# A change to a kernel

A Trainium2 kernel in raw Bass. Each change is traced through the code before it is run; then its result is given, and at the end why.

## The inputs

From the reference program:

~~~python
kernel_name = 'mk_sandwich_d2_jaxref_r4_273b7a'
~~~

The reference program's inputs, by name, type and shape:

~~~text
L0_attn_x: float32 [8, 512, 256]
L0_attn_qkv_w: float32 [256, 768]
L0_attn_qkv_b: float32 [768]
L0_attn_rq_w: float32 [256, 64]
L0_attn_rq_b: float32 [64]
L0_attn_rkv_w: float32 [256, 128]
L0_attn_rkv_b: float32 [128]
L0_attn_rout_w: float32 [64, 256]
L0_attn_rout_b: float32 [256]
L0_attn_out_w: float32 [256, 256]
L0_attn_out_b: float32 [256]
L0_attn_gl_w: float32 [16, 1]
L0_attn_gr_w: float32 [16, 1]
L0_ffn_W1: float32 [1024, 256]
L0_ffn_b1: float32 [1024]
L0_ffn_W2: float32 [256, 1024]
L0_ffn_b2: float32 [256]
L1_attn_W_r: float32 [256, 256]
L1_attn_W_k: float32 [256, 256]
L1_attn_W_v: float32 [256, 256]
L1_attn_W_w: float32 [256, 256]
L1_attn_W_o: float32 [256, 256]
L1_attn_u: float32 [16, 16]
L1_attn_tm_r: float32 [256]
L1_attn_tm_k: float32 [256]
L1_attn_tm_v: float32 [256]
L1_attn_tm_w: float32 [256]
L1_attn_ln_w: float32 [16]
L1_attn_ln_b: float32 [16]
L1_ffn_input_ids: int32 [2, 128]
L1_ffn_gate_w: float32 [16, 256]
L1_ffn_gate_b: float32 [16]
L1_ffn_w13: float32 [16, 256, 256]
L1_ffn_w2: float32 [16, 256, 128]
L1_ffn_w13_s: float32 [256, 256]
L1_ffn_w2_s: float32 [256, 128]
~~~

## The kernel

This version passes the check below. Parts that the changes do not touch are left out, as marked.

~~~python
from contextlib import ExitStack
import concourse.bass as bass
from concourse import mybir
F32 = mybir.dt.float32
F32R = mybir.dt.float32r
BF16 = mybir.dt.bfloat16
ALU = mybir.AluOpType
ACT = mybir.ActivationFunctionType
X = mybir.AxisListType.X
P = 128
B, S, D = 8, 512, 256
NT, NK = S // P, D // P
H, HD = 16, 16
LH, LD, NLAT = 4, 64, 64
CHUNK = S // NLAT
FF = 1024
NF = FF // P
NE, TOPK, INTER = 16, 4, 128
ROUTE_SCALE = 2.5
EPS = 1e-5
NEG = -1e30
# ... lines 22 to 27 stand in the diff
    lat_ps=2, lat_sub=2, lat_exp=2, lat_turned=NT, lat_probs=NT, lat_out=1, lat_normed=1, lat_nt=1, lat_nt_sb=1,
    remote_ps=1, remote=1, remote_gr=1,
    stack_q=NPAIR, stack_k=NPAIR, stq_sb=NPAIR, stk_sb=NPAIR, scores=NPAIR * NT, negmax=NPAIR * NT,
# ... lines 31 to 38 stand in the diff
N_LOC = NPAIR * NT
STEPS_A = (["norm1", "turn1", "q", "k", "v", "lat_scores", "lat_turn0", "lat_turn1", "lat_out", "lat_nt", "remote", "scores0"]
           + [f"local{n}" for n in range(N_LOC + 1)] + ["gate", "mix", "out", "resid1", "norm2", "turn2"]
           + [f"ffn{f}" for f in range(NF + 2)] + ["ffn_y", "ffn_tok", "resid2"])
STEPS_HEAD = (["rnorm", "rturn", "rmix0", "rmix1", "rmix2", "rmix3", "rproj0", "rproj1", "rproj2", "rproj3", "rbonus", "rspread"]
              + [f"scan{n}" for n in range(N_SCAN + 2)])
STEPS_TAIL = ["o_tok", "o_var", "wait0", "wait1", "wait2", "wait3", "wait4", "wait5", "o_norm", "o_back", "o_out", "rresid"]
ORDER = dict(
    tensor="aararaarrrrrararaaraararrararararararararararararararaaraarraarararaaararararaararaarraararrraararaaaaaaaaaarraaarrrrrrrrr",
    vector="araararrraraaaarrrraararrrarararararararararararararaararaarraaraararaararararaaararaararrraaarraraarrrrraaaaarraaaarararr",
    scalar="aaarrararrrrarraaararaaarrrrararaararraarraararraaraarraaraararraaraaararraararaaaarrraaarrrraaaraaraaaaaaaaaaarrrrrrrrrrr",
    gpsimd="aarrarrrrrraaraaaaraaraaaaaaaaaaarrrarrrrrrarrrrraaaaaaaaaaaraaaaaaaaarrrrrrrrrrrrrraarrraarraaaaaaaaaaaaarrarrarrrrrrrrra",
)
# ... lines 52 to 62 left out
def batches_woven(eng, order, attention_ffn, rwkv_head, rwkv_tail):
    weave(order, [(STEPS_A, attention_ffn(0))], [])
    with eng.Fori(1, B) as b:
        weave(order, [(STEPS_A, attention_ffn(b))], [(STEPS_HEAD, rwkv_head(b - 1)), (STEPS_TAIL, rwkv_tail(b - 1))])
    weave(order, [], [(STEPS_HEAD, rwkv_head(B - 1)), (STEPS_TAIL, rwkv_tail(B - 1))])
def program(nc, t, out):
    x3 = nc.dram_tensor("x_after_rwkv", (B, S, D), F32, kind="Internal").ap()
# ... lines 70 to 73 left out
        self.eng, self.sem, self.per, self.n, self.base = eng, sem, per, 0, 0
    def start(self, b):
        self.base, self.n = b * self.per, 0
    def link(self, ins, tick=None):
# ... lines 78 to 84 left out
def mid_token_layers(nc, t, x3):
    with ExitStack() as ctx:
        def sb(name, shape, dt=F32):
            return ctx.enter_context(nc.sbuf_tensor(name, shape, dt))
        bank = [ctx.enter_context(nc.psum_tensor(f"bank{i}", [P, 512], F32)) for i in range(8)]
        sem = {n: ctx.enter_context(nc.semaphore(n)) for n in PER}
        loaded = ctx.enter_context(nc.semaphore("loaded"))
        const_ready = ctx.enter_context(nc.semaphore("const_ready"))
        tern_sum = ctx.enter_context(nc.semaphore("tern_sum"))
        tern_tot = ctx.enter_context(nc.semaphore("tern_tot"))
        setup_own = ctx.enter_context(nc.semaphore("setup_own"))
        s_zero = ctx.enter_context(nc.semaphore("s_zero"))
        act_own = ctx.enter_context(nc.semaphore("act_own"))
        ident = sb("ident", [P, P])
        ident_b = sb("ident_b", [P, P], BF16)
# ... lines 100 to 106 stand in the diff
        lmask = sb("lmask", [P, NT, LH * NLAT], BF16)
        wmask = sb("wmask", [P, 2, 2 * P], BF16)
        row_loc = sb("row_loc", [P, NT, H])
        row_lat = sb("row_lat", [P, NT, LH])
        wqkv = sb("wqkv", [P, NK, 3 * D])
        qkb = sb("qkb", [P, 4])
        wrq = sb("wrq", [P, NK, LD])
        rqb = sb("rqb", [LD, 1])
        wrkv = sb("wrkv", [P, NK, 2 * LD])
        rkb = sb("rkb", [LD, 1])
        rvb = sb("rvb", [LD, LD])
        wrout = sb("wrout", [LD, D])
        wout = sb("wout", [P, NK, D])
# ... lines 120 to 122 left out
        glr = sb("glr", [P, 2, HD])
# ... lines 124 to 135 left out
        xT = sb("xT", [P, NK, S])
# ... lines 137 to 140 left out
        hiT = sb("hiT", [P, 4, S], F32R)
        loT = sb("loT", [P, 4, S], F32R)
        work = sb("work", [P, 12, S])
        stq = sb("stq", [P, 2, S], F32R)
        stk = sb("stk", [P, 2, 2, S], F32R)
        rsum = sb("rsum", [P, NT, H])
        rinv = sb("rinv", [P, NT, H])
        nmx = sb("nmx", [P, N_LOC, 2])
        small = sb("small", [P, 6, 64])
        pt = sb("pt", [P, 2, 512])
        probs = sb("probs", [P, 4, 512])
        v_tok = sb("v_tok", [P, NT, D])
        poolx = sb("poolx", [P, 2, NK, NLAT])
        rk_bd = sb("rk_bd", [LD, LH, NLAT])
        rv_sb = sb("rv_sb", [LD, LD])
        x_b = sb("x_b", [P, NT, D])
# ... lines 157 to 165 stand in the diff
        xn, y_tok = work[:, 10:12, :], work[:, 0:2, :]
        r_xn = r_work[:, 0:2, :]
        as_tiles = lambda a: a.rearrange("p a (c d) -> p (a c) d", d=D)
        heads = lambda a: a.rearrange("p a (h d) -> p (a h) d", d=HD)
        A0, A1, A2, A3, A4, R0, R1, R2 = bank
        RB = (R0, R1, R2)
        def row_of(n):
            return 4 * (n % 4) + n % HD // 4
        def p_slot(n):
            i = n % 8
            return p_buf[:, i, :] if i < 4 else r_work[:, (0, 1, 4, 5)[i - 4], :]
        def at(b, name, k):
            return b * PER[name] + k
        raw = work[:, :, :].rearrange("p a s -> p (a s)")
        n_load = [0]
        block = ctx.enter_context(nc.Block())
        def bc(ap, *shape):
            return ap.broadcast_to(shape)
        @block.sync
        def _(sp):
            def load(dst, src):
                n_load[0] += 1
                sp.dma_start(dst, src).then_inc(loaded, 16)
            load(ident[:], t["c_ident"])
            load(blockones[:], t["c_blockones"])
            load(ones, t["c_ones"])
            load(parmask[:], t["c_parmask"])
            load(lhmask[:], t["c_lhmask"])
            load(row_loc[:], t["c_rowloc"])
            load(row_lat[:], t["c_rowlat"])
            load(mhalf[:], t["c_mhalf"])
            load(wqkv[:], t["wqkv"].rearrange("(k p) n -> p k n", p=P))
            load(qkb[:], t["qkb"])
            load(wrq[:], t["wrq"].rearrange("(k p) n -> p k n", p=P))
            load(rqb[:], t["rqb"])
            load(wrkv[:], t["wrkv"].rearrange("(k p) n -> p k n", p=P))
            load(rkb[:], t["rkb"])
            load(rvb[:], t["rvb"].partition_broadcast(LD))
            load(wrout[:], t["wrout"])
            load(wout[:], t["wout"].rearrange("(k p) n -> p k n", p=P))
            load(vb[:], t["vb"].partition_broadcast(P))
            load(routb[:], t["routb"].partition_broadcast(P))
            load(outb[:], t["outb"].partition_broadcast(P))
            load(glr[:, 0, :], t["gl"].partition_broadcast(P))
            load(glr[:, 1, :], t["gr"].partition_broadcast(P))
            load(b1[:], t["b1"])
            load(b2[:], t["b2"])
            load(wrk[:, 1:5], t["wrk"][1:5].rearrange("w (k p) n -> p w k n", p=P))
            load(r_work[:, 0, :], t["wrk"][0].rearrange("(k p) n -> p k n", p=P))
            load(tm[:], t["tm"])
            load(u_c[:], t["u"])
# ... lines 217 to 225 stand in the diff
            rows = lambda ap: ap.rearrange("o (t p) d -> p (o t) d", p=P)
            def next_x(b):
                sp.wait_ge(sem["x_free"], at(b, "x_free", 1))
                sp.dma_start(x_new[:], rows(t["x"][bass.ds(b + 1, 1)])).then_inc(sem["x_in"], 16)
            def store(b):
# ... lines 231 to 241 stand in the diff
        def _(ve):
            V = nc.vector
            own = Own(ve, setup_own, 0)
            ve.wait_ge(loaded, 16 * n_load[0])
            V.tensor_copy(ident_b[:], ident[:])
            own.link(V.memset(sel_sum[:].rearrange("p a m -> p (a m)"), 0.0))
            own.link(V.tensor_copy(headones[:].rearrange("p (j h) -> p j h", h=8),
                                   bc(blockones[:].rearrange("p (h j) -> p j h", j=HD)[:, 0:1, :], P, HD, 8)))
            for a in range(4):
                V.tensor_copy(sel_sum[:, a, 8 * a:8 * a + 8], headones[:, 0:8])
            for k in range(NK):
# ... lines 253 to 259 stand in the diff
            V.tensor_scalar(qkb[:, 0:2], qkb[:, 0:2], 0.25, None, ALU.mult)
            V.tensor_scalar(wqkv[:, :, 0:D], wqkv[:, :, 0:D], 0.25, None, ALU.mult)
            for i in range(2):
                V.tensor_reduce(small[:, i, 0:1], raw[:, 2048 * i:2048 * i + 2048], X, ALU.add,
                                apply_absolute_value=True).then_inc(tern_sum, 1)
            ve.wait_ge(tern_tot, 1)
            for i in range(2):
                own.link(V.tensor_scalar(small[:, i, 1:2], bank[0][:, i:i + 1], 1.0 / (FF * D), 1e-8, ALU.mult, ALU.max))
                own.link(V.tensor_scalar(small[:, i, 2:3], small[:, i, 1:2], 0.5, None, ALU.mult))
                own.link(V.tensor_scalar(small[:, i, 3:4], small[:, i, 1:2], -0.5, None, ALU.mult))
                w = raw[:, 2048 * i:2048 * i + 2048]
                neg = hiT[:].rearrange("p a s -> p (a s)")
                dst = (w1t, w2t)[i][:].rearrange("p a s -> p (a s)")
                own.link(V.tensor_scalar(neg, w, small[:, i, 3:4], None, ALU.is_lt))
                own.link(V.scalar_tensor_tensor(dst, w, small[:, i, 2:3], neg.bitcast(F32), ALU.is_gt, ALU.subtract))
            V.memset(r_xT[:, :, 0:1], 0.0).then_inc(const_ready, 1)
            def stats(b, own, side, n, src):
# ... lines 277 to 282 left out
                V.tensor_scalar(vare[:, side], mv[:, side, :, 1], EPS, None, ALU.add).then_inc(sem[("var", "r_var")[side]], 1)
                rs = ("rstd", "r_rstd")[side]
                ve.wait_ge(sem[rs], at(b, rs, n))
            def normalize(side, dst, src, name):
                for i in range(NT):
                    ins = V.tensor_scalar(as_tiles(dst)[:, i, :], src(i), mv[:, side, i, 0:1], rstd[:, side, i:i + 1],
                                          ALU.subtract, ALU.mult)
# ... lines 290 to 292 left out
            def attention_ffn(b):
# ... lines 294 to 300 left out
                own.link(V.tensor_reduce(poolx[:, 0], xT[:].rearrange("p k (l c) -> p k l c", c=CHUNK), X, ALU.add))
                V.tensor_scalar(poolx[:, 1], poolx[:, 0], 1.0 / CHUNK, None, ALU.mult).then_inc(sem["pooled"], 1)
                yield "turn1"
                def low(hi, lo, i, src):
                    ve.wait_ge(sem[hi], at(b, hi, i % 2 + 1))
                    V.scalar_tensor_tensor(loT[:, i, :], src[:], qkb[:, i:i + 1], hiT[:, i, :].bitcast(F32),
                                           ALU.add, ALU.subtract).then_inc(sem[lo], 1)
# ... lines 308 to 310 left out
                def v_out(i, src):
                    ve.wait_ge(sem["v_ps"], at(b, "v_ps", i + 1))
                    V.tensor_tensor(v_tok[:, 2 * i:2 * i + 2, :], src[:].rearrange("p (a d) -> p a d", a=2),
                                    bc(vb[:].unsqueeze(1), P, 2, D), ALU.add).then_inc(sem["v_sb"], 1)
# ... lines 315 to 320 left out
                for h in range(LH):
                    V.tensor_scalar(rk_bd[:, h, :], A4[0:LD, 0:NLAT], rkb[:, 0:1], lhmask[:, h:h + 1], ALU.add, ALU.mult)
                V.tensor_tensor(rv_sb[:], A4[0:NLAT, NLAT:NLAT + LD], rvb[:], ALU.add).then_inc(sem["rk_sb"], 1)
                yield "v"
                lsub, lexp = work[:, 0:2, :], work[:, 2:4, :]
                for i, src in enumerate((A0, A1)):
# ... lines 327 to 329 left out
                    V.tensor_tensor(lsub[:, i, :].rearrange("p (a l) -> p a l", l=NLAT), ps,
                                    bc(small[:, 0, 8 * i:8 * i + 8].unsqueeze(2), P, 8, NLAT), ALU.subtract
# ... lines 332 to 334 left out
                own.link(V.tensor_reduce(small[:, 1, 0:16], lexp.rearrange("p a (h l) -> p (a h) l", l=NLAT), X, ALU.add))
                own.link(V.reciprocal(small[:, 2, 0:16], small[:, 1, 0:16]))
                own.link(V.tensor_tensor(small[:, 3, 0:16], small[:, 2, 0:16], row_lat[:].rearrange("p a h -> p (a h)"), ALU.mult))
# ... lines 338 to 340 left out
                V.tensor_tensor(work[:, 4, 0:256].rearrange("p (a d) -> p a d", d=16), A4[:, 0:256].rearrange("p (a d) -> p a d", d=16),
                                bc(small[:, 3, 0:16].unsqueeze(2), P, 16, 16), ALU.mult).then_inc(sem["lat_normed"], 1)
                yield "lat_out"
                yield "lat_nt"
                def stack_k(p):
                    ve.wait_ge(sem["stack_k"], at(b, "stack_k", p + 1))
                    for par in range(2):
                        ins = V.tensor_scalar(stk[:, p % 2, par, :], A4[:], parmask[:, par:par + 1], None, ALU.mult)
# ... lines 349 to 356 left out
                for i, src in enumerate((A2, A3)):
                    ins = V.tensor_tensor(rem[:, i, :].rearrange("p (a d) -> p a d", a=2), src[:].rearrange("p (a d) -> p a d", a=2),
                                          bc(routb[:].unsqueeze(1), P, 2, D), ALU.add)
# ... lines 360 to 379 left out
                own.link(V.tensor_tensor(rinv[:], rinv[:], row_loc[:], ALU.mult))
                loc, c1 = work[:, 0:2, :], work[:, 2:4, :]
                V.tensor_tensor(heads(loc), heads(loc_raw), bc(rinv[:].rearrange("p a h -> p (a h)").unsqueeze(2), P, 64, HD), ALU.mult
                                ).then_inc(sem["loc"], 1)
                ve.wait_ge(sem["loc"], at(b, "loc", 1))
                own.link(V.tensor_tensor(heads(c1), heads(loc), bc(glr[:, 0, :].unsqueeze(1), P, 64, HD), ALU.mult))
                ve.wait_ge(sem["remote_gr"], at(b, "remote_gr", 1))
                own.link(V.tensor_tensor(c1, c1, work[:, 10:12, :], ALU.add))
                V.tensor_reduce(small[:, 4, :], heads(c1), X, ALU.add).then_inc(sem["gate_z"], 1)
                yield "gate"
                ve.wait_ge(sem["gate_e"], at(b, "gate_e", 1))
                own.link(V.tensor_scalar(small[:, 5, :], small[:, 5, :], 1.0, None, ALU.add))
                own.link(V.reciprocal(small[:, 5, :], small[:, 5, :]))
                ve.wait_ge(sem["diff"], at(b, "diff", 1))
                own.link(V.tensor_tensor(heads(c1), heads(work[:, 4:6, :]), bc(small[:, 5, :].unsqueeze(2), P, 64, HD), ALU.mult))
                V.tensor_tensor(c1, c1, rem, ALU.add).then_inc(sem["mixed"], 1)
                yield "mix"
                ve.wait_ge(sem["out_ps"], at(b, "out_ps", 1))
                yt = as_tiles(y_tok)
                for i, src in enumerate((A2, A3)):
                    ins = V.tensor_tensor(yt[:, 2 * i:2 * i + 2, :], src[:].rearrange("p (a d) -> p a d", a=2),
                                          bc(outb[:].unsqueeze(1), P, 2, D), ALU.add)
# ... lines 402 to 407 left out
                V.tensor_tensor(x_tok[:], x_new[:], as_tiles(xn), ALU.add).then_inc(sem["x_free"], 1)
# ... lines 409 to 414 left out
                for k, src in enumerate((A0, A1)):
                    ins = V.tensor_tensor(loT[:, k, :], src[:], hiT[:, k, :].bitcast(F32), ALU.subtract)
                ins.then_inc(sem["f_lo"], 1)
                yield "turn2"
                for f in range(NF + 2):
                    if f < NF:
                        ve.wait_ge(sem["g_hi"], at(b, "g_hi", f + 1))
                        V.tensor_tensor(stk[:, 0, f % 2, :], work[:, f % 2, :], stq[:, f % 2, :].bitcast(F32), ALU.subtract
# ... lines 423 to 430 left out
                V.tensor_tensor(x_tok[:], x_tok[:], as_tiles(xn), ALU.add).then_inc(sem["a_final"], 1)
                own.end()
                yield "resid2"
            def rwkv_head(b):
                own = Own(ve, sem["own_b"], PER["own_b"])
                own.start(b)
                ve.wait_ge(sem["a_final"], at(b, "a_final", 1))
                stats(b, own, 1, 1, lambda i: x_tok[:, i, :])
                normalize(1, r_xn, lambda i: x_tok[:, i, :], "r_normed")
                yield "rnorm"
                ve.wait_ge(sem["r_xt"], at(b, "r_xt", 2))
                dx = r_work[:, 0:2, :]
                own.link(V.tensor_tensor(dx, r_xT[:, :, 1:S + 1], r_xT[:, :, 0:S], ALU.subtract))
                yield "rturn"
                for w in range(4):
                    for k in range(NK):
# ... lines 447 to 457 stand in the diff
                ve.wait_ge(sem["dec"], at(b, "dec", 2))
                V.tensor_scalar(dec, dec, 0.9999000049998333, None, ALU.mult).then_inc(sem["decay"], 1)
                ve.wait_ge(sem["r_f"], at(b, "r_f", 2))
                V.tensor_tensor(r_work[:, 10:12, :], rf, ek, ALU.mult).then_inc(sem["rb"], 1)
                yield "rproj3"
# ... lines 463 to 476 stand in the diff
                    if n + 1 < N_SCAN:
                        kv(n + 1)
                    if n < N_SCAN:
# ... lines 480 to 486 stand in the diff
                        ve.wait_ge(sem["summed"], at(b, "summed", 4 * g + 4))
                        ve.wait_ge(sem["bonus"], at(b, "bonus", 1))
                        V.tensor_tensor(o_f[:, g, :], o_f[:, g, :], R2[:], ALU.add).then_inc(sem["o_sb"], 1)
                    if n == N_SCAN + 1:
                        own.end()
                    yield f"scan{n}"
            def rwkv_tail(b):
                own = Own(ve, sem["own_c"], PER["own_c"])
                own.start(b)
                rf = r_work[:, 8:10, :]
                ve.wait_ge(sem["o_tok"], at(b, "o_tok", 1))
                od, osq, on = r_work[:, 4:6, :], r_work[:, 6:8, :], r_work[:, 2:4, :]
                by_head = lambda ap: ap.rearrange("p (x j h) -> p x h j", j=HD, h=8)
                for i, src in enumerate((R0, R1)):
                    ins = V.tensor_reduce(r_small[:, 0, 32 * i:32 * i + 32].rearrange("p (x h) -> p x h", h=8), by_head(src[:]), X, ALU.add)
                own.link(ins)
                own.link(V.tensor_scalar(r_small[:, 1, :], r_small[:, 0, :], 1.0 / HD, None, ALU.mult))
                for i, src in enumerate((R0, R1)):
                    ins = V.tensor_tensor(od[:, i, :].rearrange("p (x h j) -> p x h j", h=8, j=HD), by_head(src[:]),
                                          bc(r_small[:, 1, 32 * i:32 * i + 32].rearrange("p (x h) -> p x h", h=8).unsqueeze(3), P, 4, 8, HD),
                                          ALU.subtract)
                ins.then_inc(sem["o_diff"], 1)
                yield "o_tok"
                ve.wait_ge(sem["o_sq"], at(b, "o_sq", 1))
                own.link(V.tensor_reduce(r_small[:, 2, :], heads(osq), X, ALU.add))
                V.tensor_scalar(r_small[:, 3, :], r_small[:, 2, :], 1.0 / HD, EPS, ALU.mult, ALU.add).then_inc(sem["o_var"], 1)
# ... lines 513 to 516 left out
                V.tensor_tensor(heads(on), heads(od), bc(r_small[:, 4, :].unsqueeze(2), P, 64, HD), ALU.mult).then_inc(sem["o_norm"], 1)
                yield "o_norm"
                ve.wait_ge(sem["o_aff"], at(b, "o_aff", 2))
                V.tensor_tensor(r_work[:, 6:8, :], r_work[:, 4:6, :], rf, ALU.mult).then_inc(sem["y_in"], 1)
# ... lines 521 to 526 left out
                V.tensor_tensor(x_b[:], x_b[:], as_tiles(r_xn), ALU.add).then_inc(sem["x_final"], 1)
# ... lines 528 to 531 left out
        def _(gp):
            G = nc.gpsimd
            gp.wait_ge(tern_tot, 1)
            G.memset(s_buf[:, :, 0:1], 0.0).then_inc(s_zero, 1)
            gp.wait_ge(const_ready, 1)
            def root(b, side, n):
                v, r = (("var", "rstd"), ("r_var", "r_rstd"))[side]
                gp.wait_ge(sem[v], at(b, v, n))
                G.tensor_tensor(rstd[:, side], vare[:, side], mhalf[:, 0:NT], ALU.pow).then_inc(sem[r], 1)
            def attention_ffn(b):
                for name in STEPS_A:
                    if name == "norm1":
                        root(b, 0, 1)
                    if name == "scores0":
                        gp.wait_ge(sem["remote"], at(b, "remote", 1))
                        G.tensor_tensor(heads(work[:, 10:12, :]), heads(work[:, 6:8, :]), bc(glr[:, 1, :].unsqueeze(1), P, 64, HD), ALU.mult
                                        ).then_inc(sem["remote_gr"], 1)
                    if name == "gate":
                        gp.wait_ge(sem["loc"], at(b, "loc", 1))
                        G.tensor_tensor(work[:, 4:6, :], work[:, 0:2, :], work[:, 6:8, :], ALU.subtract).then_inc(sem["diff"], 1)
# ... lines 552 to 558 left out
            def rwkv_head(b):
                rf = r_work[:, 8:10, :]
                for name in STEPS_HEAD:
                    if name == "rnorm":
                        root(b, 1, 1)
                    if name == "scan0":
                        gp.wait_ge(s_zero, 1)
                        gp.wait_ge(sem["r_f"], at(b, "r_f", 2))
                    n = int(name[4:]) if name.startswith("scan") else -1
                    if 0 <= n < N_SCAN:
                        gp.wait_ge(sem["state"], at(b, "state", n + 1))
                        if n >= 8:
                            gp.wait_ge(sem["summed"], at(b, "summed", n // 4 - 1))
                        G.tensor_tensor(p_slot(n), s_buf[:, n % 2, 0:S], rf[:, n // HD, :], ALU.mult).then_inc(sem["rs"], 1)
# ... lines 573 to 583 left out
        def _(sc):
            A = nc.scalar.activation
            sc.wait_ge(const_ready, 1)
            def attention_ffn(b):
                yield "norm1"
                for k, src in enumerate((A0, A1)):
                    sc.wait_ge(sem["turned"], at(b, "turned", k + 1))
                    A(xT[:, k, :], src[:], ACT.Copy).then_inc(sem["evened"], 1)
                yield "turn1"
                for i, src in enumerate((A2, A3)):
                    sc.wait_ge(sem["q_ps"], at(b, "q_ps", i + 1))
                    A(hiT[:, i, :], src[:], ACT.Identity, bias=qkb[:, i:i + 1]).then_inc(sem["q_hi"], 1)
                yield "q"
                for i, src in enumerate((A0, A1)):
                    sc.wait_ge(sem["k_ps"], at(b, "k_ps", i + 1))
                    A(hiT[:, 2 + i, :], src[:], ACT.Identity, bias=qkb[:, 2 + i:3 + i]).then_inc(sem["k_hi"], 1)
                yield "k"
                sc.wait_ge(sem["rq_ps"], at(b, "rq_ps", 1))
                A(work[0:LD, 5, :], A3[0:LD, :], ACT.Identity, bias=rqb[:, 0:1]).then_inc(sem["rq_sb"], 1)
                yield "v"
                for i in range(2):
                    sc.wait_ge(sem["lat_sub"], at(b, "lat_sub", i + 1))
                    A(work[:, 2 + i, :], work[:, i, :], ACT.Exp, scale=0.25).then_inc(sem["lat_exp"], 1)
                yield "lat_scores"
                for half in range(2):
                    for c, src in enumerate((A2, A3)):
                        i = 2 * half + c
                        sc.wait_ge(sem["lat_turned"], at(b, "lat_turned", i + 1))
                        A(work[0:NLAT, 8 + i, :], src[0:NLAT, :], ACT.Copy).then_inc(sem["lat_probs"], 1)
                    yield f"lat_turn{half}"
                yield "lat_out"
                def stack_q(p):
                    sc.wait_ge(sem["stack_q"], at(b, "stack_q", p + 1))
                    A(stq[:, p % 2, :], A4[:], ACT.Copy).then_inc(sem["stq_sb"], 1)
                def exps(n):
# ... lines 619 to 621 left out
                    for h in range(2):
                        ins = A(probs[:, i, h * w:h * w + w], bank[n % 2][:, h * w:h * w + w], ACT.Exp, bias=nmx[:, n, h:h + 1],
# ... lines 624 to 626 left out
                A(work[0:LD, 5, :], A0[0:LD, :], ACT.Copy).then_inc(sem["lat_nt_sb"], 1)
# ... lines 628 to 632 left out
                for n in range(N_LOC + 1):
# ... lines 634 to 637 left out
                    if n < N_LOC:
                        w = 256 if n % NT == 0 else 512
                        sc.wait_ge(sem["p_turned"], at(b, "p_turned", n + 1))
                        A(pt[:, n % 2, 0:w], A2[:, 0:w], ACT.Copy).then_inc(sem["p_sb"], 1)
                    yield f"local{n}"
                sc.wait_ge(sem["gate_z"], at(b, "gate_z", 1))
                A(small[:, 5, :], small[:, 4, :], ACT.Exp, scale=-1.0).then_inc(sem["gate_e"], 1)
                yield "gate"
                for k, src in enumerate((A0, A1)):
                    sc.wait_ge(sem["mixed_t"], at(b, "mixed_t", k + 1))
                    A(work[:, 8 + k, :], src[:], ACT.Copy).then_inc(sem["mixed_sb"], 1)
                yield "mix"
# ... lines 650 to 652 left out
                for k, src in enumerate((A0, A1)):
                    sc.wait_ge(sem["turned"], at(b, "turned", 2 + k + 1))
                    A(hiT[:, k, :], src[:], ACT.Copy).then_inc(sem["evened"], 1)
                yield "turn2"
                for f in range(NF + 2):
                    if f < NF:
                        sc.wait_ge(sem["h_ps"], at(b, "h_ps", f + 1))
                        if f >= 2:
                            sc.wait_ge(sem["g_lo"], at(b, "g_lo", f - 1))
                        g_ins = A(work[:, f % 2, :], bank[f % 3][:], ACT.Gelu, bias=b1[:, f:f + 1])
                        g_ins.then_inc(act_own, 1)
                        if f >= 2:
                            sc.wait_ge(sem["f_y"], at(b, "f_y", f - 1))
                        sc.wait_ge(act_own, b * NF + f + 1)
                        A(stq[:, f % 2, :], work[:, f % 2, :], ACT.Copy).then_inc(sem["g_hi"], 1)
                    yield f"ffn{f}"
                sc.wait_ge(sem["f_y"], at(b, "f_y", NF))
                for k, src in enumerate((A3, A4)):
                    A(work[:, 2 + k, :], src[:], ACT.Identity, bias=b2[:, k:k + 1]).then_inc(sem["fy_sb"], 1)
                yield "ffn_y"
# ... lines 673 to 679 stand in the diff
                A(x_b[:], x_tok[:], ACT.Copy).then_inc(sem["x_kept"], 1)
                yield "rnorm"
                for k in range(NK):
                    sc.wait_ge(sem["r_turned"], at(b, "r_turned", k + 1))
                    A(r_xT[:, k, 1:S + 1], RB[k][:], ACT.Copy).then_inc(sem["r_xt"], 1)
                yield "rturn"
                for w in range(4):
                    yield f"rmix{w}"
# ... lines 688 to 695 stand in the diff
                    A(kf[:, g, :], RB[(4 + g) % 3][:], ACT.Copy)
                    A(ek[:, g, :], RB[(4 + g) % 3][:], ACT.Exp, bias=u_c[:, g:g + 1]).then_inc(sem["k_f"], 1)
                yield "rproj1"
                yield "rproj2"
                sc.wait_ge(sem["proj"], at(b, "proj", 6))
                for g in range(2):
                    A(dec[:, g, :], RB[(6 + g) % 3][:], ACT.Sigmoid).then_inc(sem["dec"], 1)
                sc.wait_ge(sem["proj"], at(b, "proj", 8))
                for g in range(2):
                    A(rf[:, g, :], RB[(8 + g) % 3][:], ACT.Sigmoid).then_inc(sem["r_f"], 1)
                yield "rproj3"
                yield "rbonus"
                yield "rspread"
                for n in range(N_SCAN + 2):
                    yield f"scan{n}"
            def rwkv_tail(b):
                for name in STEPS_TAIL:
                    if name == "o_tok":
                        sc.wait_ge(sem["o_diff"], at(b, "o_diff", 1))
                        A(r_work[:, 6:8, :], r_work[:, 4:6, :], ACT.Square).then_inc(sem["o_sq"], 1)
                    if name == "o_back":
                        sc.wait_ge(sem["o_back"], at(b, "o_back", 1))
                        for g, src in enumerate((R2, R0)):
                            A(r_work[:, 4 + g, :], src[:], ACT.Identity, bias=lnwb[:, 1:2], scale=lnwb[:, 0:1]).then_inc(sem["o_aff"], 1)
# ... lines 720 to 722 left out
        def _(pe):
# ... lines 724 to 747 left out
            def attention_ffn(b):
# ... lines 749 to 845 left out
                for n in range(N_LOC + 1):
# ... lines 847 to 860 left out
                    if n:
# ... lines 862 to 867 left out
                        for h in range(2):
                            hh = 2 * p + h
                            for c, kb in enumerate(blocks):
                                ins = T.matmul(A3[:, 32 * i + 16 * h:32 * i + 16 * h + 16],
                                               pt[:, m % 2, (h * len(blocks) + c) * P:(h * len(blocks) + c + 1) * P],
                                               v_tok[:, kb, hh * HD:(hh + 1) * HD], start=c == 0, stop=c == len(blocks) - 1)
# ... lines 874 to 883 left out
                yield "mix"
# ... lines 885 to 922 left out
            def rwkv_head(b):
                yield "rnorm"
                turn(b, "r_normed", 0, "r_turned", (R0, R1), r_xn)
                yield "rturn"
                def proj(w):
                    pe.wait_ge(sem["mix"], at(b, "mix", 2 * w + 2))
                    if w == 0:
                        pe.wait_ge(sem["r_xt"], at(b, "r_xt", 2))
                    if w == 1:
                        pe.wait_ge(sem["v_f"], at(b, "v_f", 1))
                    if w == 2:
                        pe.wait_ge(sem["v_f"], at(b, "v_f", 2))
                        pe.wait_ge(sem["k_f"], at(b, "k_f", 1))
                    if w == 3:
                        pe.wait_ge(sem["k_f"], at(b, "k_f", 2))
                        pe.wait_ge(sem["dec"], at(b, "dec", 1))
                    for g in range(2):
                        project(RB[(2 + 2 * w + g) % 3][:], wrk[:, w, :, g * P:(g + 1) * P], r_work[:, 2 + 2 * w:4 + 2 * w, :]
                                ).then_inc(sem["proj"], 1)
                for w in range(4):
                    yield f"rmix{w}"
                proj(0)
                yield "rproj0"
                proj(1)
                yield "rproj1"
                proj(2)
                yield "rproj2"
                proj(3)
                yield "rproj3"
                pe.wait_ge(sem["rb"], at(b, "rb", 1))
                for g, dst in enumerate((R1, R2)):
# ... lines 954 to 969 stand in the diff
                        quad = n // 4 - 1
                        g, a = divmod(quad, 4)
                        pe.wait_ge(sem["rs"], at(b, "rs", 4 * quad + 4))
                        if a == 0 and g:
                            pe.wait_ge(sem["o_sb"], at(b, "o_sb", g))
                        for c in range(4):
# ... lines 976 to 983 stand in the diff
                for i in range(NT):
                    for g in range(2):
                        ins = T.transpose((R0, R1)[i // 2][:, (i % 2) * D + g * P:(i % 2) * D + (g + 1) * P],
                                          r_work[:, 10 + g, i * P:(i + 1) * P], ident[:])
                ins.then_inc(sem["o_tok"], 1)
                yield "o_tok"
                yield "o_var"
                for i in range(6):
                    yield f"wait{i}"
                yield "o_norm"
                pe.wait_ge(sem["o_norm"], at(b, "o_norm", 1))
                for g, dst in enumerate((R2, R0)):
                    for i in range(NT):
                        c = (i % 2) * D + g * P
                        ins = T.transpose(dst[:, i * P:(i + 1) * P], r_work[:, 2 + i // 2, c:c + P], ident[:])
# ... lines 999 to 1001 left out
                to_tokens((R1, R2), r_work[:, 6:8, :], wrk[:, 4]).then_inc(sem["w_ps"], 1)
# ... lines 1003 to 1014 left out
def expert_layer(nc, t, x3, out):
    with ExitStack() as ctx:
        def sb(name, shape, dt=F32):
            return ctx.enter_context(nc.sbuf_tensor(name, shape, dt))
        bank = [ctx.enter_context(nc.psum_tensor(f"mbank{i}", [P, 512], F32)) for i in range(8)]
        gate_bank, up_bank, c_bank, y_bank, side = bank[0:2], bank[2:4], bank[4], bank[5:7], bank[7]
        sem = {n: ctx.enter_context(nc.semaphore("m_" + n)) for n in PER2}
# ... lines 1022 to 1040 left out
        xh = [sb(f"m_xh{i}", [P, NK, S], F32R) for i in range(2)]
        xl = [sb(f"m_xl{i}", [P, NK, S], F32R) for i in range(2)]
        combT = [sb(f"combT{i}", [64, S], F32R) for i in range(2)]
        xn = sb("m_xn", [P, NT, D])
        xf = sb("m_xf", [P, NK, S])
# ... lines 1046 to 1059 left out
        sg = sb("sg", [P, 3, S])
        hf = sb("hf", [P, 3, S])
        hh = sb("hh", [P, 3, S], F32R)
        hl = sb("hl", [P, 3, S], F32R)
        yT = sb("yT", [P, NK, S])
        def at(b, name, k):
            return b * PER2[name] + k
        def bc(ap, *shape):
            return ap.broadcast_to(shape)
        def batches(eng, body):
            body(0, 0, True, False)
            with eng.Fori(0, B // 2 - 1) as i:
                body(i * 2 + 1, 1, False, False)
                body(i * 2 + 2, 0, False, False)
            body(B - 1, 1, False, True)
# ... lines 1075 to 1078 left out
        def _(sp):
            sp.dma_start(ident[:], t["c_ident"]).then_inc(loaded, 16)
            sp.dma_start(gate_w[:], t["gate_w"].rearrange("(k p) n -> p k n", p=P)).then_inc(loaded, 16)
            sp.dma_start(gate_b[:], t["gate_b"].partition_broadcast(P)).then_inc(loaded, 16)
            sp.dma_start(mhalf[:], t["c_mhalf"][:, 0:NT]).then_inc(loaded, 16)
            sp.dma_start(euler[:], t["c_euler"]).then_inc(loaded, 16)
            sp.dma_start(sel_raw[:], t["c_sele"]).then_inc(loaded, 16)
            for i in range(2):
                sp.dma_start(x_tok[i][:], rows(x3[i:i + 1])).then_inc(sem["x_in"], 16)
            for e in range(NX):
                if e >= 2:
                    sp.wait_ge(w_split, e - 1)
                sp.dma_start(w_raw[:, e % 2, 0:W13], t["w13"][e].rearrange("(k p) n -> p k n", p=P)).then_inc(w_loaded[e % 2], 16)
                sp.dma_start(w_raw[:, e % 2, W13:], t["w2e"][e]).then_inc(w_loaded[e % 2], 16)
            def store(b, par):
                sp.wait_ge(sem["x_final"], at(b, "x_final", 1))
                sp.dma_start(rows(out[bass.ds(b, 1)]), x_tok[par][:]).then_inc(sem["x_out"], 16)
            def exchange(b, par):
                store(b, par)
                sp.wait_ge(sem["x_out"], at(b, "x_out", 16))
                sp.dma_start(x_tok[par][:], rows(x3[bass.ds(b + 2, 1)])).then_inc(sem["x_in"], 16)
            with sp.Fori(0, B // 2 - 1) as i:
                exchange(i * 2, 0)
                exchange(i * 2 + 1, 1)
            store(B - 2, 0)
            store(B - 1, 1)
            sp.wait_ge(sem["x_out"], B * 16)
        @block.vector
        def _(ve):
# ... lines 1108 to 1114 left out
            def stats(own, b, side_, src):
# ... lines 1116 to 1121 left out
                V.tensor_scalar(vare[:, side_], mv[:, side_, :, 1], EPS, None, ALU.add).then_inc(sem["var0" if side_ == 0 else "var1"], 1)
            def norm(b, par):
                ve.wait_ge(sem["rstd0"], at(b, "rstd0", 1))
                for i in range(NT):
                    V.tensor_scalar(xn[:, i, :], x_tok[par][:, i, :], mv[:, 0, i, 0:1], rstd[:, 0, i:i + 1], ALU.subtract, ALU.mult
                                    ).then_inc(sem["normed"], 1)
            def x_low(b, par, k):
                ve.wait_ge(sem["x_f"], at(b, "x_f", k + 1))
                V.tensor_tensor(xl[par][:, k, :], xf[:, k, :], xh[par][:, k, :].bitcast(F32), ALU.subtract).then_inc(sem["x_lo"], 1)
            def route(b):
# ... lines 1132 to 1134 left out
                own.link(V.tensor_scalar(re_[:], re_[:], 1.0, None, ALU.add))
                own.link(V.reciprocal(score[:].rearrange("p a e -> p (a e)"), re_[:]))
                own.link(V.tensor_tensor(biased[:, :, 0:NE], score[:], bc(gate_b[:].unsqueeze(1), P, NT, NE), ALU.add), tick)
# ... lines 1138 to 1144 left out
                own.link(V.tensor_tensor(comb[:], comb[:], score[:], ALU.mult))
                own.link(V.tensor_reduce(csum[:, 0, :], comb[:], X, ALU.add))
                own.link(V.reciprocal(csum[:, 1, :], csum[:, 0, :]))
                own.link(V.tensor_tensor(comb[:], comb[:], bc(csum[:, 1, :].unsqueeze(2), P, NT, NE), ALU.mult))
                own.link(V.tensor_scalar(comb[:], comb[:], ROUTE_SCALE, None, ALU.mult))
                V.memset(tick, 0.0).then_inc(sem["comb"], 1)
                own.end()
            def comb_low(b, par):
                ve.wait_ge(sem["comb_hi"], at(b, "comb_hi", 1))
                V.tensor_tensor(combT[par][32:32 + NE, :], side[0:NE, :], combT[par][0:NE, :].bitcast(F32), ALU.subtract
# ... lines 1155 to 1164 left out
            def end_norm(b, par):
                ve.wait_ge(sem["rstd1"], at(b, "rstd1", 1))
                for i in range(NT):
                    ins = V.tensor_scalar(yn[:, i, :], y_tok[:, i, :], mv[:, 1, i, 0:1], rstd[:, 1, i:i + 1], ALU.subtract, ALU.mult)
                own_end.link(ins)
                V.tensor_tensor(x_tok[par][:], x_tok[par][:], yn[:], ALU.add).then_inc(sem["x_final"], 1)
                own_end.end()
            def hidden(b, e):
# ... lines 1173 to 1175 left out
                if e < NE:
                    own_hidden.link(V.tensor_tensor(sg[:, sl, :], sg[:, sl, :], up_bank[e % 2][:], ALU.mult))
                    ve.wait_ge(sem["c_ps"], at(b, "c_ps", e + 1))
                    V.tensor_tensor(hf[:, sl, :], sg[:, sl, :], c_bank[:], ALU.mult).then_inc(sem["h_f"], 1)
                else:
                    V.tensor_tensor(hf[:, sl, :], sg[:, sl, :], up_bank[e % 2][:], ALU.mult).then_inc(sem["h_f"], 1)
            def low(b, e):
                ve.wait_ge(sem["h_hi"], at(b, "h_hi", e + 1))
                V.tensor_tensor(hl[:, e % 3, :], hf[:, e % 3, :], hh[:, e % 3, :].bitcast(F32), ALU.subtract).then_inc(sem["h_lo"], 1)
            def weights_low(e):
                ve.wait_ge(w_hi_made, e + 1)
                V.tensor_tensor(w_lo[:, e, :], w_raw[:, e % 2, :], w_hi[:, e, :].bitcast(F32), ALU.subtract).then_inc(w_split, 1)
# ... lines 1188 to 1224 left out
            low(B - 1, NX - 1)
            end_stats(B - 1)
            end_norm(B - 1, 1)
        @block.gpsimd
        def _(gp):
# ... lines 1230 to 1247 left out
            root(B - 1, 1)
        @block.scalar
        def _(sc):
            A = nc.scalar.activation
            def weights_high(e):
                sc.wait_ge(w_loaded[e % 2], 32 * (e // 2 + 1))
                A(w_hi[:, e, :], w_raw[:, e % 2, :], ACT.Copy).then_inc(w_hi_made, 1)
            for e in range(LEAD):
                weights_high(e)
            def x_parts(b, par, k):
                sc.wait_ge(sem["turned"], at(b, "turned", k + 1))
                A(xh[par][:, k, :], side[:], ACT.Copy)
                A(xf[:, k, :], side[:], ACT.Copy).then_inc(sem["x_f"], 1)
            def route_logits(b):
                sc.wait_ge(sem["route_ps"], at(b, "route_ps", 1))
                A(rz[:], side[:, 0:NT * NE], ACT.Copy, scale=-1.0).then_inc(sem["route_z"], 1)
            def comb_high(b, par):
                sc.wait_ge(sem["comb_ps"], at(b, "comb_ps", 1))
                A(combT[par][0:NE, :], side[0:NE, :], ACT.Copy).then_inc(sem["comb_hi"], 1)
            def silu(b, e):
                sc.wait_ge(sem["gate_ps"], at(b, "gate_ps", e + 1))
                A(sg[:, e % 3, :], gate_bank[e % 2][:], ACT.Silu).then_inc(sem["silu"], 1)
            def high(b, e):
                sc.wait_ge(sem["h_f"], at(b, "h_f", e + 1))
                A(hh[:, e % 3, :], hf[:, e % 3, :], ACT.Copy).then_inc(sem["h_hi"], 1)
            def y_out(b):
                sc.wait_ge(sem["y_acc"], at(b, "y_acc", NX))
                for k in range(NK):
                    A(yT[:, k, :], y_bank[k][:], ACT.Copy).then_inc(sem["y_sb"], 1)
            def y_tokens(b, half):
                sc.wait_ge(sem["y_turned"], at(b, "y_turned", half + 1))
                A(y_tok[:, 2 * half:2 * half + 2, :].rearrange("p a d -> p (a d)"), side[:], ACT.Copy).then_inc(sem["y_tok"], 1)
# ... lines 1280 to 1305 left out
            high(B - 1, NX - 1)
            y_out(B - 1)
            for half in range(2):
                y_tokens(B - 1, half)
        @block.tensor
        def _(pe):
# ... lines 1312 to 1402 left out
            for e in (NX - 2, NX - 1):
                down(B - 1, e, False)
            for half in range(2):
                turn_y(B - 1, half)
def constants():
# ... lines 1408 to 1411 left out
    block = (p[:, None] // HD == p[None, :] // HD).astype(f)
    c["c_blockones"] = block
    c["c_selo"] = (np.arange(HD + P)[None, :] == HD + p[:, None] // HD * HD).astype(f)
    c["c_selv"] = np.stack([block * (p[:, None] % HD == j) for j in range(HD)], 1).reshape(P, HD * P).astype(f)
# ... lines 1416 to 1423 left out
    c["c_parmask"] = np.stack([(p % 32 // HD == par) for par in range(2)], 1).astype(f)
# ... lines 1425 to 1442 left out
def kernel(**inputs):
# ... lines 1444 to 1476 left out
    out = nc.dram_tensor("out_0", (B, S, D), F32, kind="ExternalOutput").ap()
# ... lines 1478 to 1480 left out
~~~

## The check

Each version is built for the chip and then run in the instruction-level simulator with its race detector on. The run must end, and the outputs must be finite and agree with the reference within bounds. A version can fail by a data race, a semaphore race, a deadlock, NaN or inf, wrong values, a read of memory that it has not written, or a refusal by the build. The simulator fills memory that was never written with NaN and refuses most reads of bytes that still belong to an earlier tile.

## Change 1, to the kernel above

~~~diff
--- before.py
+++ after.py
@@ -22,6 +22,7 @@
 BIG = 3e38
 NPAIR = H // 2
 PAIRS = 4
+VSLOTS = 4
 PER = dict(
     x_in=16, var=4, rstd=4, normed=2 * NT, turned=2 * NK, evened=2 * NK, x_free=1, a_final=1, own_a=24,
     pooled=1, q_ps=2, k_ps=2, v_ps=2, rq_ps=1, rkv_ps=1, q_hi=2, k_hi=2, q_lo=2, k_lo=2, v_sb=2, rq_sb=1, rk_sb=1,
@@ -31,8 +32,8 @@
     probs=NPAIR * NT, p_turned=NPAIR * NT, p_sb=NPAIR * NT, local_ps=NPAIR, local_raw=NPAIR,
     loc=1, diff=1, gate_z=1, gate_e=1, mixed=1, mixed_t=2, mixed_sb=2, out_ps=1,
     f_lo=1, h_ps=NF, g_hi=NF, g_lo=NF, f_y=NF, fy_sb=2, fy_tok=1,
-    r_var=2, r_rstd=2, r_normed=NT, r_turned=NK, r_xt=NK, mix=8, proj=8, v_f=2, v_lo=1, k_f=2, dec=2, decay=1, r_f=2,
-    rb=1, bonus_ps=1, bonus=1, v_bc=2 * HD, kv=2 * HD, state=2 * HD, rs=2 * HD, summed=8, o_sb=2, o_tok=1, o_diff=1, o_sq=1,
+    r_var=2, r_rstd=2, r_normed=NT, r_turned=NK, r_xt=NK, mix=8, proj=8, v_f=2, k_f=2, dec=2, decay=1, r_f=2,
+    rb=1, bonus_ps=1, bonus=1, v_bc0=128, v_bc1=128, v_bc2=128, v_bc3=128, kv=2 * HD, state=2 * HD, rs=2 * HD, summed=8, o_sb=2, o_tok=1, o_diff=1, o_sq=1,
     o_var=1, o_rstd=1, o_norm=1, o_back=1, o_aff=2, y_in=1, w_ps=1, x_final=1, x_out=16, own_b=3, own_c=6, x_kept=1,
 )
 N_SCAN = 2 * HD
@@ -100,7 +101,6 @@
         blockones = sb("blockones", [P, P])
         sel_sum = sb("sel_sum", [P, 4, 32])
         headones = sb("headones", [P, P])
-        sel_v = sb("sel_v", [P, HD, P], F32R)
         sel_qk = sb("sel_qk", [P, PAIRS, 4, P], F32R)
         parmask = sb("parmask", [P, 2])
         lhmask = sb("lhmask", [LD, LH])
@@ -157,9 +157,8 @@
         r_xT = sb("r_xT", [P, NK, S + 2])
         r_work = sb("r_work", [P, 12, S])
         r_small = sb("r_small", [P, 5, 64])
-        v_hi = sb("v_hi", [P, NK, S], F32R)
-        v_lo = sb("v_lo", [P, NK, S], F32R)
-        kvb = sb("kvb", [P, 2, S])
+        v_f = sb("v_f", [P, NK, S])
+        v_bc = sb("v_bc", [P, VSLOTS, S])
         s_buf = sb("s_buf", [P, 2, S + 2])
         p_buf = sb("p_buf", [P, 4, S])
         ones = s_buf[:, 0, 0:P]
@@ -217,9 +216,6 @@
             load(lnwb[:], t["lnwb"])
             load(raw[:, 0:2048], t["w1"].rearrange("(k p) n -> p k n", p=P))
             load(raw[:, 2048:4096], t["w2"].rearrange("(k p) n -> p k n", p=P))
-            sel_rows = t["c_selv"].rearrange("(h j) n -> j h n", j=HD)
-            for j in range(HD):
-                load(raw[8 * j:8 * j + 8, 4096:6144], sel_rows[j])
             load(xT[:, 0, :], t["c_wmask"])
             load(x_tok[:].rearrange("p a d -> p (a d)"), t["c_lmask"])
             load(probs[:].rearrange("p a d -> p (a d)"), t["c_selqk"])
@@ -231,11 +227,23 @@
                 sp.wait_ge(sem["x_final"], at(b, "x_final", 1))
                 sp.dma_start(rows(x3[bass.ds(b, 1)]), x_b[:]).then_inc(sem["x_out"], 16)
             sp.dma_start(x_new[:], rows(t["x"][0:1])).then_inc(sem["x_in"], 16)
+            def spread_v(b):
+                for n in range(N_SCAN):
+                    g, j, slot = n // HD, row_of(n), n % VSLOTS
+                    if n % HD == 0:
+                        sp.wait_ge(sem["v_f"], at(b, "v_f", g + 1))
+                    if n >= VSLOTS:
+                        sp.wait_ge(sem["kv"], at(b, "kv", n - VSLOTS + 1))
+                    sp.dma_start(v_bc[:, slot, :].rearrange("(h i) s -> h i s", i=HD), bc(v_f[8 * j:8 * j + 8, g, :].unsqueeze(1), 8, HD, S)
+                                 ).then_inc(sem[f"v_bc{slot}"], 16)
             next_x(0)
             with sp.Fori(1, B - 1) as b:
+                spread_v(b - 1)
                 next_x(b)
                 store(b - 1)
+            spread_v(B - 2)
             store(B - 2)
+            spread_v(B - 1)
             store(B - 1)
             sp.wait_ge(sem["x_out"], B * 16)
         @block.vector
@@ -253,7 +261,6 @@
                 for g in range(2):
                     V.tensor_copy(wrk[:, 0, k, g * P:(g + 1) * P].rearrange("p (j h) -> p j h", j=HD),
                                   r_work[:, 0, k * D + g * P:k * D + (g + 1) * P].rearrange("p (h j) -> p j h", j=HD))
-            V.tensor_copy(sel_v[:].rearrange("p a m -> p (a m)"), raw[:, 4096:6144])
             V.tensor_copy(wmask[:].rearrange("p a m -> p (a m)"), xT[:, 0, 0:512])
             V.tensor_copy(lmask[:].rearrange("p a m -> p (a m)"), x_tok[:].rearrange("p a d -> p (a d)"))
             V.tensor_copy(sel_qk[:].rearrange("p a c m -> p (a c m)"), probs[:].rearrange("p a d -> p (a d)"))
@@ -447,11 +454,7 @@
                         V.scalar_tensor_tensor(r_work[:, 2 + 2 * w + k, :], dx[:, k, :], tm[:, w, k:k + 1], r_xT[:, k, 0:S],
                                                ALU.mult, ALU.add).then_inc(sem["mix"], 1)
                     yield f"rmix{w}"
-                vf, kf, ek, dec, rf = (r_work[:, i:i + 2, :] for i in (0, 2, 4, 6, 8))
-                for g in range(2):
-                    ve.wait_ge(sem["v_f"], at(b, "v_f", g + 1))
-                    ins = V.tensor_tensor(v_lo[:, g, :], vf[:, g, :], v_hi[:, g, :].bitcast(F32), ALU.subtract)
-                ins.then_inc(sem["v_lo"], 1)
+                kf, ek, dec, rf = (r_work[:, i:i + 2, :] for i in (2, 4, 6, 8))
                 yield "rproj0"
                 yield "rproj1"
                 yield "rproj2"
@@ -463,14 +466,15 @@
                 o_f = r_work[:, 10:12, :]
                 ve.wait_ge(sem["bonus_ps"], at(b, "bonus_ps", 1))
                 for g, src in enumerate((R1, R2)):
-                    ins = V.tensor_tensor(o_f[:, g, :], vf[:, g, :], src[:], ALU.mult)
+                    ins = V.tensor_tensor(o_f[:, g, :], v_f[:, g, :], src[:], ALU.mult)
                 ins.then_inc(sem["bonus"], 1)
                 yield "rbonus"
                 def kv(n):
-                    ve.wait_ge(sem["v_bc"], at(b, "v_bc", n + 1))
+                    landed = f"v_bc{n % VSLOTS}"
+                    ve.wait_ge(sem[landed], at(b, landed, 16 * (n // VSLOTS + 1)))
                     if n >= 2:
                         ve.wait_ge(sem["state"], at(b, "state", n - 1))
-                    V.tensor_tensor(kvb[:, n % 2, :], kf[:, n // HD, :], RB[n % 2][:], ALU.mult).then_inc(sem["kv"], 1)
+                    V.tensor_tensor(RB[n % 2][:], kf[:, n // HD, :], v_bc[:, n % VSLOTS, :], ALU.mult).then_inc(sem["kv"], 1)
                 kv(0)
                 yield "rspread"
                 for n in range(N_SCAN + 2):
@@ -480,7 +484,7 @@
                         ve.wait_ge(sem["kv"], at(b, "kv", n + 1))
                         if n >= 2:
                             ve.wait_ge(sem["rs"], at(b, "rs", n - 1))
-                        V.tensor_tensor_scan(s_buf[:, n % 2, 1:S + 1], dec[:, n // HD, :], kvb[:, n % 2, :], 0.0, ALU.mult, ALU.add
+                        V.tensor_tensor_scan(s_buf[:, n % 2, 1:S + 1], dec[:, n // HD, :], RB[n % 2][:], 0.0, ALU.mult, ALU.add
                                              ).then_inc(sem["state"], 1)
                     if n > 1 and n % HD == 1:
                         g = n // HD - 1
@@ -673,7 +677,7 @@
                 yield "ffn_tok"
                 yield "resid2"
             def rwkv_head(b):
-                vf, kf, ek, dec, rf = (r_work[:, i:i + 2, :] for i in (0, 2, 4, 6, 8))
+                kf, ek, dec, rf = (r_work[:, i:i + 2, :] for i in (2, 4, 6, 8))
                 sc.wait_ge(sem["a_final"], at(b, "a_final", 1))
                 if not (isinstance(b, int) and b == 0):
                     sc.wait_ge(sem["x_out"], at(b, "x_out", 0))
@@ -688,8 +692,7 @@
                 sc.wait_ge(sem["mix"], at(b, "mix", 8))
                 for g in range(2):
                     sc.wait_ge(sem["proj"], at(b, "proj", g + 1))
-                    A(v_hi[:, g, :], RB[(2 + g) % 3][:], ACT.Copy)
-                    A(vf[:, g, :], RB[(2 + g) % 3][:], ACT.Copy).then_inc(sem["v_f"], 1)
+                    A(v_f[:, g, :], RB[(2 + g) % 3][:], ACT.Copy).then_inc(sem["v_f"], 1)
                 yield "rproj0"
                 sc.wait_ge(sem["proj"], at(b, "proj", 4))
                 for g in range(2):
@@ -954,16 +957,6 @@
                     ins = T.matmul(dst[:], headones[:], r_work[:, 10 + g, :], start=True, stop=True)
                 ins.then_inc(sem["bonus_ps"], 1)
                 yield "rbonus"
-                def spread_v(n):
-                    g, j = n // HD, row_of(n)
-                    if n >= 2:
-                        pe.wait_ge(sem["kv"], at(b, "kv", n - 1))
-                    T.matmul(RB[n % 2][:], sel_v[:, j, :], v_hi[:, g, :], start=True, stop=False)
-                    T.matmul(RB[n % 2][:], sel_v[:, j, :], v_lo[:, g, :], start=False, stop=True).then_inc(sem["v_bc"], 1)
-                pe.wait_ge(sem["v_lo"], at(b, "v_lo", 1))
-                spread_v(0)
-                pe.wait_ge(sem["bonus"], at(b, "bonus", 1))
-                spread_v(1)
                 yield "rspread"
                 for n in range(N_SCAN + 2):
                     if n >= 5 and n % 4 == 1:
@@ -976,8 +969,6 @@
                             ins = T.matmul(R2[32 * c:32 * c + 32, :], sel_sum[:, a, :], p_slot(4 * quad + c),
                                            start=a == 0, stop=a == 3)
                         ins.then_inc(sem["summed"], 1)
-                    if n + 2 < N_SCAN:
-                        spread_v(n + 2)
                     yield f"scan{n}"
             def rwkv_tail(b):
                 pe.wait_ge(sem["o_sb"], at(b, "o_sb", 2))
~~~

### Trace

1. The diff, hunk by hunk.
- `VSLOTS = 4` is new.
- In `PER`, `v_lo` and `v_bc` go and `v_bc0..3=128` come.
- `sel_v`, `v_hi`, `v_lo` and `kvb` go; `v_f` [P,2,512] and `v_bc` [P,4,512] come, both F32.
- The load of `c_selv` into `raw[:, 4096:6144]` and its copy into `sel_v` go.
- The sync engine gains `spread_v(b)`: 32 DMAs from `v_f` into the `v_bc` slots.
- VectorE loses the `v_lo` subtraction and its `v_f` waits. `kv(n)` now reads `v_bc` and writes `RB[n % 2]` (R0/R1). The scan reads that bank.
- ScalarE writes only `v_f`.
- TensorE loses `spread_v` and its waits on `kv`, `v_lo` and `bonus`.

2. Space. Per partition, 8 KiB + 4 + 4 + 4 go and 4 + 8 KiB come, so usage shrinks by 8 KiB. Two more semaphores exist. The name `v_f` now serves a semaphore and a tensor; `probs` already does both. No shortage here.

3. Slot counts. For slot 0, n = 0, 4, ..., 28 is eight DMAs of 16, which makes 128 and matches `v_bc0=128`. `kv(0)` waits for 16, `kv(17)` (slot 1, 17 // 4 = 4) for 80, and `kv(31)` (slot 3) for 128. Can two DMAs in flight fill one count? The DMA for n = 4 follows `sp.wait_ge(sem["kv"], at(b, "kv", 1))`. `kv(0)` increments that after its own wait for 16 on `v_bc0`. One DMA per semaphore is in flight, as the Trainium skill's DMA page asks: one semaphore per in-flight slot.

4. Slot reuse. The n = 4 DMA overwrites slot 0 after `kv` ≥ 1; n = 17 overwrites slot 1 after `kv` ≥ 14, where `kv(13)` was its last reader; n = 31 waits for 28, and `kv(27)` was the last reader of slot 3. Across batches, n = 0 waits for `v_f` of the new batch. ScalarE makes that after `mix` 8, which VectorE increments after the old batch's `kv(31)`. The wrap is ordered.

5. `v_f` reuse. ScalarE overwrites `v_f` after `mix` 8. By then VectorE has waited for every DMA count of the old batch and has done the bonus read. In the batch itself, n = 0 waits for `v_f` 1 and n = 16 for `v_f` 2. Does VectorE's bonus read lack an order after its dropped `v_f` waits? It has passed `dec` 2 and `r_f` 2, which ScalarE, strict FIFO per the Trainium skill's PSUM page, increments after both `v_f` writes. Nothing is open.

6. PSUM. R0 before `kv(0)`: ScalarE last reads it for `r_f` (g = 1, (8+1) % 3 = 0), and VectorE has waited for `r_f` 2. R1 before `kv(1)`: ScalarE read it for `dec`, then TensorE wrote the bonus and VectorE read it; `bonus_ps` was waited for, and the bonus read stands earlier on VectorE. `kv(2)` overwrites R0 after `state` ≥ 1 and `kv(31)` overwrites R1 after `state` ≥ 30, so the scan two back has finished. The scan waits for `kv` n + 1. TensorE next takes R0/R1 in the tail after `o_sb` 2, which VectorE sends at n = 33, after scan 31.

7. Removed TensorE waits. `bonus` guarded R1, and through later order R2. TensorE's first `summed` write into R2 at n = 5 waits for `rs` 4; GpSimd makes these after `state`, and the scans follow the bonus read. R2 stays protected. The `kv` waits guarded only banks TensorE no longer writes there.

8. Operands. `kv` has two SBUF inputs, both from partition 0, and an fp32 PSUM output. The scan has one PSUM tensor input, within the one-PSUM-input rule.

9. Sync order. The queue runs `spread_v(b-1)`, `next_x(b)`, `store(b-1)`. Can it hold back something the spread needs? x for batch b was fetched by `next_x(b-1)` in the previous trip, and `x_out` for the head of b-1 came from `store(b-2)`. At b = 1 only `next_x(0)` precedes. The last trip, b = 6, runs `spread_v(5)`, then loads x[7]; afterwards `spread_v(6)`, `store(6)`, `spread_v(7)`, `store(7)`. There is no cycle.

10. Values. `row_of(0)` = 0, `row_of(17)` = 4, `row_of(31)` = 15. Partitions 8j..8j+7 of `v_f` hold row j of eight heads, since `wrk[:, 0]` is permuted to (j h). Head h belongs on partitions 16h..16h+15, which `"(h i) s -> h i s"` names. The old selector was `block * (p % HD == j)`, the same map.

11. The destination pattern. It is [16 rows, 8], [1 row, 16], [1, 512]: dim 1 steps whole partitions. The Trainium skill's DMA page warns that such an SBUF pattern builds and runs but mis-addresses on silicon, because later steps stay in the partition's row. There, partition 16h would take all sixteen copies 8 KiB apart, partition 1 of `v_bc` would stay unwritten, and `kv(0)` would read it. Does that occur in this check? The SBUF page says flat indexing reads such a step as a move to another partition, and that the chip differs. Which reading the simulator takes for a DMA is not stated. The builder is described as accepting it. Under flat indexing every partition of the slot is written before `kv` reads it. The point stays open.

12. Remaining places. `raw[:, 4096:6144]` loses a load, but its only printed setup reader, the `sel_v` copy, goes too. The printed setup reductions read only 0:4096. `p_slot` keeps `r_work` 0 and 1, no longer shared with `vf`.

13. Weighing. Every count, slot and bank order closes. The riskiest new access is the DMA into `v_bc`; for order it is closed by `ve.wait_ge(sem[landed], at(b, landed, 16 * (n // VSLOTS + 1)))`. Its partition split is a real hazard on the chip and the main doubt. With flat addressing in the simulator, a pass is expected narrowly; otherwise an unwritten read in `kv(0)` comes first.

Verdict before the run: it passes the check (chance of passing: 56 in 100).

### Result

The version was refused by the build.

~~~text
AssertionError: Cannot rearrange SBTensorHandle or PSumTensorHandle across different partitions
  line 71, in program: mid_token_layers(nc, t, x3)
  line 183, in mid_token_layers: @block.sync
  line 241, in _: spread_v(b - 1)
  line 237, in spread_v: sp.dma_start(v_bc[:, slot, :].rearrange("(h i) s -> h i s", i=HD), bc(v_f[8 * j:8 * j + 8, g, :].unsqueeze(1), 8, HD, S)
~~~

## Trying a fix

Step 11 found it: the `rearrange` in `spread_v` splits the partitions of `v_bc` into two dims, and line 237, reached from 241, is refused for that. The head blocking has to stand in DRAM, with an unsplit 128-partition destination; no other printed DMA splits SBUF partitions.

~~~diff
--- before.py
+++ after.py
@@ -34,5 +34,5 @@
     f_lo=1, h_ps=NF, g_hi=NF, g_lo=NF, f_y=NF, fy_sb=2, fy_tok=1,
     r_var=2, r_rstd=2, r_normed=NT, r_turned=NK, r_xt=NK, mix=8, proj=8, v_f=2, k_f=2, dec=2, decay=1, r_f=2,
-    rb=1, bonus_ps=1, bonus=1, v_bc0=128, v_bc1=128, v_bc2=128, v_bc3=128, kv=2 * HD, state=2 * HD, rs=2 * HD, summed=8, o_sb=2, o_tok=1, o_diff=1, o_sq=1,
+    rb=1, bonus_ps=1, bonus=1, v_rows=32, v_bc0=128, v_bc1=128, v_bc2=128, v_bc3=128, kv=2 * HD, state=2 * HD, rs=2 * HD, summed=8, o_sb=2, o_tok=1, o_diff=1, o_sq=1,
     o_var=1, o_rstd=1, o_norm=1, o_back=1, o_aff=2, y_in=1, w_ps=1, x_final=1, x_out=16, own_b=3, own_c=6, x_kept=1,
 )
@@ -160,4 +160,5 @@
         v_f = sb("v_f", [P, NK, S])
         v_bc = sb("v_bc", [P, VSLOTS, S])
+        v_rows = nc.dram_tensor("v_rows_spread", (2, P, HD, S), F32, kind="Internal").ap()
         s_buf = sb("s_buf", [P, 2, S + 2])
         p_buf = sb("p_buf", [P, 4, S])
@@ -233,7 +234,9 @@
                     if n % HD == 0:
                         sp.wait_ge(sem["v_f"], at(b, "v_f", g + 1))
+                        sp.dma_start(v_rows[g], bc(v_f[:, g, :].unsqueeze(1), P, HD, S)).then_inc(sem["v_rows"], 16)
+                        sp.wait_ge(sem["v_rows"], at(b, "v_rows", 16 * (g + 1)))
                     if n >= VSLOTS:
                         sp.wait_ge(sem["kv"], at(b, "kv", n - VSLOTS + 1))
-                    sp.dma_start(v_bc[:, slot, :].rearrange("(h i) s -> h i s", i=HD), bc(v_f[8 * j:8 * j + 8, g, :].unsqueeze(1), 8, HD, S)
+                    sp.dma_start(v_bc[:, slot, :], v_rows[g, 8 * j:8 * j + 8].rearrange("h i s -> (h i) s")
                                  ).then_inc(sem[f"v_bc{slot}"], 16)
             next_x(0)
~~~

`v_bc` keeps its 128 partitions, and the (h i) merge touches only contiguous DRAM rows. Two writes of 16 give `v_rows=32`; each is awaited before its loads. The next batch's write follows `v_f`, hence `mix` 8, `kv(31)` and every old load. New risks are one semaphore, 8 MiB of DRAM and the zero-step source. The PSUM operands and the unread `c_selv` meet the build and check for the first time, so a hidden fault remains possible. Chance of passing: 73 in 100.

The patched version failed with a data race.

~~~text
RaceCondition: Single-core race (core 0)
WRITE(bank6) without proper synchronization with prior op READ(bank6) which is DVE instruction #253, but this WRITE is only synchronized with DVE instructions through #252.
Prior Instruction I-850 : DVE TensorTensor wait:S[bonus_ps]>=R[DVE_DVE_batches_woven_fori_692_i_snap_695] out=[dt.float32@r_work_set+5120:[[6144, 128], [1, 512]]] in=[dt.float32@v_f_set:[[1024, 128], [1, 512]], dt.float32@bank6_set:[[512, 128], [1, 512]]] op=AluOpType.mult 
Current Instruction I-869 : DVE TensorTensor wait:S[v_bc1]>=R[DVE_tmp_864] out=[dt.float32@bank6_set:[[512, 128], [1, 512]]] in=[dt.float32@r_work_set+1024:[[6144, 128], [1, 512]], dt.float32@v_bc_set+512:[[2048, 128], [1, 512]]] op=AluOpType.mult  update:S[kv]++1
~~~

### A second try, on top of the first

The refusal is gone: the run reaches the scan, so the first cause and patch held, and a fault of change 1 that the refusal hid now shows. bank6 is R1. I-850, DVE #253, is the bonus product for g = 0, reading `v_f` and R1; I-869, waiting on `v_bc1`, is `kv(1)`, which writes R1 but is synchronized only through #252. Both run on VectorE, where step 6 took program order as enough. Formerly TensorE waited for `bonus` before `spread_v(1)` wrote R1; change 1 dropped that wait and made VectorE the writer. VectorE must itself wait for `bonus` 1, which the g = 1 product sends. Placed before `kv(0)`, the wait also reaches TensorE's `summed` write to R2 through `kv`, `state` and `rs`.

~~~diff
--- before.py
+++ after.py
@@ -479,4 +479,5 @@
                         ve.wait_ge(sem["state"], at(b, "state", n - 1))
                     V.tensor_tensor(RB[n % 2][:], kf[:, n // HD, :], v_bc[:, n % VSLOTS, :], ALU.mult).then_inc(sem["kv"], 1)
+                ve.wait_ge(sem["bonus"], at(b, "bonus", 1))
                 kv(0)
                 yield "rspread"
~~~

`bonus` 1 comes from the second bonus product, after #253 on the same engine, so `kv(1)` is then ordered behind both reads. No count changes, and the awaited instruction stands earlier on VectorE, so no cycle arises. Later reuse of R0 and R1 already follows `state` n - 1 and, in the tail, `o_sb` 2. What remains is a later fault in the DRAM path or the left-out lines. Chance of passing: 84 in 100.

The patched version passed the check.

The run confirms both repairs together, and the first try's run, which got past the build, shows the refusal gone; nothing ran on a chip. The patch cures both faults for the check. It gives up the direct SBUF-to-SBUF copy, and `kv(0)`, which writes R0, now waits for `bonus` too; before `kv(1)` would do for R1. "has to stand in DRAM" overstates: the message objects only to the split destination.

## Why change 1 failed

The deciding rule comes from the message: the partition axis of an `SBTensorHandle` or `PSumTensorHandle` may not be split by a rearrange. The Trainium skill's DMA page lists such a view as one that builds and runs but mis-addresses. The two disagree on building, and the message decides here. The old code was clear of it: `c_selv` was split as a DRAM tensor and loaded into plain partition ranges, and TensorE did the spreading.

The second fault's rule comes from the race report: a read by an earlier VectorE instruction counts as ordered before a later VectorE write only once its completion has been covered by a wait or an explicit drain. Before the change VectorE wrote the products to `kvb`, and `pe.wait_ge(sem["bonus"], at(b, "bonus", 1))` stood before TensorE's next write to R1 and to R2.

On a chip. The build refuses this version, so no program exists and nothing reaches a chip.

The trace in hindsight. Step 11 reached the right expression and took "builds and runs" as a statement about this builder: "The builder is described as accepting it." The only question left was how the simulator would address the pattern, so refusal was never weighed. Step 13 repeats this, offering only a pass or an unwritten read, and its "Every count, slot and bank order closes" is false for the banks.

The printed code gave a hint. The other printed rearranges of SBUF and PSUM tensors keep `p` alone in front, as in `"p a d -> p (a d)"`. A leading axis is split only on DRAM tensors, such as `t["c_selv"].rearrange("(h j) n -> j h n", j=HD)`.

Step 6 closed R1 with "the bonus read stands earlier on VectorE", and step 7 closed R2 with "the scans follow the bonus read". The first is position in the queue and not a completion wait. Step 7 saw that the removed wait had guarded R1, but did not ask what now did so for `kv(1)`. The race report shows that the detector objects for R1; the patched version waits for `bonus` before `kv(0)`.

The space and slot counts recount correctly.

To carry over. When a change adds a rearrange of an `SBTensorHandle` or `PSumTensorHandle`, in a DMA or in an engine's operand, check whether it splits the partition axis; this builder refuses that, although the DMA page describes such a view as building. When a change moves a bank's writer onto the engine that last read the bank, look for a completion wait between the two, since queue order alone does not satisfy the race detector.
